# A change to a kernel

A Trainium2 kernel in raw Bass. Each change is traced through the code before it is run; then its result is given, and at the end why.

## The inputs

From the reference program:

~~~python
kernel_name = 'mk_conv_preact_d1_conv_nchw256_r4_c3fd2f'
_drawn_inputs = setup_inputs
def setup_inputs(seed: int=0):
    np.random.seed(seed)
    _w = jnp.asarray
    def _rec_inputs():
        import jax
        import jax.numpy as jnp
        _gk = jax.random.key(seed)
        x = -0.0001732 + 1 * jax.random.normal(jax.random.fold_in(_gk, 1), (8, 64, 48, 48), jnp.float32)
        return x
    x = _rec_inputs()
    def _L0_conv_setup():
        import jax, jax.numpy as jnp
        import numpy as np
        B, IN_C, OUT_C, K, S, H, W = (8, 64, 64, 3, 8, 48, 48)
        key = jax.random.key(seed)
        k1, k2, k3, k4, k5 = jax.random.split(key, 5)
        fan_in = IN_C * K * K
        return {'x': jax.random.normal(k1, (B, IN_C, H, W), jnp.float32), 'coupler_w': jax.random.normal(k2, (S, IN_C, 1, 1), jnp.float32) * 0.05, 'coupler_b': jax.random.normal(k3, (S,), jnp.float32) * 0.05, 'weight': jax.random.normal(k4, (OUT_C, IN_C, S, K, K), jnp.float32) * (1.0 / np.sqrt(fan_in)), 'bias': jax.random.normal(k5, (OUT_C,), jnp.float32) * 0.05}
    _L0_conv_all = _L0_conv_setup()
    _L0_conv_in = {k: v for k, v in _L0_conv_all.items() if k in ('coupler_w', 'coupler_b', 'weight', 'bias')}
    del _L0_conv_all
    return {'x': x, 'L0_conv_coupler_w': _L0_conv_in['coupler_w'], 'L0_conv_coupler_b': _L0_conv_in['coupler_b'], 'L0_conv_weight': _L0_conv_in['weight'], 'L0_conv_bias': _L0_conv_in['bias']}
def setup_inputs(seed=0):
    import zlib
    import numpy as np
    out = dict(_drawn_inputs(seed))
    spreads = {}
    factors = {'L0_conv_coupler_b': 3.982}
    for name, (base, spread) in spreads.items():
        noise = np.random.default_rng([zlib.crc32(name.encode()), seed]).standard_normal(out[name].shape)
        drawn = base * np.exp(spread * noise) if base else spread * noise
        out[name] = jnp.asarray(drawn.astype(out[name].dtype))
    for name, factor in factors.items():
        out[name] = (out[name] * factor).astype(out[name].dtype)
    return out
~~~

## The kernel

This version passes the check below. Parts that the changes do not touch are left out, as marked.

~~~python
from contextlib import ExitStack
from concourse import mybir
F32 = mybir.dt.float32
F16 = mybir.dt.float16
I32 = mybir.dt.int32
ALU = mybir.AluOpType
ACT = mybir.ActivationFunctionType
AX = mybir.AxisListType
P = 128
IMAGES, C, H, W = 8, 64, 48, 48
SETS, K = 8, 3
HW = H * W
ROUNDS = IMAGES // 2
PW = W // 2
PAIRS = H * PW
TPI = PAIRS // P
TILES = 2 * TPI
PADDED = (H + 2) * PW
N = SETS * C
POINTS = (1, 2, 0, 3)
NP = len(POINTS)
CHUNK = 384
CHUNKS = HW // CHUNK
LOADS = 3
EPS = 1e-5
# ... lines 26 to 45 stand in the diff
            return ctx.enter_context(nc.sbuf_tensor(name, shape, dt))
        def sem(name):
            return ctx.enter_context(nc.semaphore(name))
        w_raw = sb("w_raw", [P, K, K, N])
# ... lines 50 to 81 stand in the diff
        norm_scale = sb("norm_scale", [P, 1])
        v_pts = sb("v_pts", [P, NP, PAIRS])
        v_head = sb("v_head", [P, NP, PADDED], F16)
        v_tail = sb("v_tail", [P, NP, PADDED], F16)
        logit = sb("logit", [P, PIX, SETS])
        top = sb("top", [P, PIX])
        total = sb("total", [P, PIX])
        mix = sb("mix", [P, PIX, SETS])
        sel_next = sb("sel_next", [P, PIX * (SETS + 1)])
        sel_now = sb("sel_now", [P, PIX * (SETS + 1)])
        op = [sb(f"op{b}", [P, 2, NP, PADDED], F16) for b in range(2)]
        op_two = [sb(f"op_two{b}", [P, 2, PADDED], F16) for b in range(2)]
        m1_sb = sb("m1_sb", [P, LOOK, N])
        high = sb("high", [P, 2, SETS // 2, C])
        half = sb("half", [P, LOOK, 2, SETS // 2, C])
        quarter = sb("quarter", [P, 2, SETS // 4, C])
        mixed = sb("mixed", [P, 2, C])
        x_res = [sb(f"x_res{b}", [P, TPI, 2, C]) for b in range(2)]
        last_prod = sb("last_prod", [P, 2, SETS, C])
        last_quarter = sb("last_quarter", [P, 2, SETS // 4, C])
        last_mixed = sb("last_mixed", [P, 2, C])
        bias_part = sb("bias_part", [P, BIAS_TILES * 2, C])
        y_out = [sb(f"y_out{b}", [P, TPI, 2, C]) for b in range(2)]
        pair = [ctx.enter_context(nc.psum_tensor(f"pair{s}", [P, 2, N], F32)) for s in range(SETS_OF_BANKS)]
        side = ctx.enter_context(nc.psum_tensor("side", [P, N], F32))
        w_bank = ctx.enter_context(nc.psum_tensor("w_bank", [P, N], F32))
        logit_ps = side[:, 0:PIX * SETS]
# ... lines 109 to 126 stand in the diff
        x_ahead = sem("x_ahead")
# ... lines 128 to 136 stand in the diff
        logit_done = sem("logit_done")
        exp_done = sem("exp_done")
        sel_done = sem("sel_done")
        sel_copied = sem("sel_copied")
        ops_in = [[sem(f"ops_in{b}_{g}") for g in range(2)] for b in range(2)]
# ... lines 142 to 159 left out
        out_v = out.rearrange("(n b) t p k -> n b p t k", b=2)
        sel_now_parts, sel_next_parts = ((sel[:, 0:PIX * SETS].rearrange("p (q s) -> p q s", s=SETS),
                                          sel[:, PIX * SETS:PIX * (SETS + 1)]) for sel in (sel_now, sel_next))
# ... lines 163 to 177 stand in the diff
        block = ctx.enter_context(nc.Block())
        @block.sync
        def _(sp):
# ... lines 181 to 183 left out
            def fill_ops(b, g, m):
                lo, pts = C * b, slice(2 * g, 2 * g + 2)
                heads = v_head[lo:lo + C, pts, :]
                wait(h_done, m * NP + 2 * g + 2)
                sp.dma_start(op[b][0:C, :, pts, :], heads.unsqueeze(1).to_broadcast([C, 2, 2, PADDED])) \
                    .then_inc(ops_in[b][g], 16)
                sp.dma_start(op[b][C:P, 1, pts, 0:PAIRS], heads[:, :, PW:PW + PAIRS]).then_inc(ops_in[b][g], 16)
                if g == 0:
                    sp.dma_start(op_two[b][C:P, :, :], v_head[lo:lo + C, 1, :].unsqueeze(1).to_broadcast([C, 2, PADDED])) \
                        .then_inc(ops_in[b][g], 16)
                else:
                    sp.dma_start(op_two[b][0:C, :, :], heads).then_inc(ops_in[b][g], 16)
                wait(t_done, m * NP + 2 * g + 2)
                sp.dma_start(op[b][C:P, 0, pts, :], v_tail[lo:lo + C, pts, :]).then_inc(ops_in[b][g], 16)
# ... lines 198 to 203 left out
                wait(out_done, n * TILES + b * TPI + t1 + 1)
                sp.dma_start(out_v[n, b, :, t0:t1, :],
                             y_out[b][:, t0:t1, :, :].rearrange("p t a c -> p t (a c)")).then_inc(stored[b], 16)
# ... lines 207 to 216 stand in the diff
            def round_(n, more):
                wait(half_done, n * TILES + SETS_OF_BANKS)
                wait(out_done, n * TILES + 1)
# ... lines 220 to 223 left out
                if more:
# ... lines 225 to 241 left out
        def _(pe):
            def group_sums(m):
                if not isinstance(m, int) or m:
                    pe.wait_ge(prep, m * PREP_CHAIN)
                pe.wait_ge(prep, m * PREP_CHAIN + 2)
                nc.tensor.matmul(group_ps[:, 0:2], mean_mat[:, :], mean_var[:, :], start=True, stop=True)
                nc.tensor.matmul(group_ps[:, 2:3], diff_mat[:, :], mean_var[:, 0:1], start=True, stop=True) \
                    .then_inc(group_done, 1)
            def logits(m):
                pe.wait_ge(t_done, m * NP + 2)
                lg = logit_ps.rearrange("p (b t a s) -> p t a b s", b=2, t=TPI, a=2)
                for t in range(TPI):
# ... lines 254 to 278 stand in the diff
                pe.wait_ge(half_done, n * TILES + i + 1)
                point(b, a, t, pair[i % SETS_OF_BANKS][:, a, :], True, first).then_inc((m1_done, m2_done)[a], 1)
            def first_points(i, n):
                if i % TPI == 0:
                    pe.wait_ge(ops_in[i // TPI][0], (n + 1) * 16 * F_PARTS)
                for a in range(2):
                    first_point(i, a, n)
            def last_points(i, n):
                b, t, s = i // TPI, i % TPI, i % SETS_OF_BANKS
                if t == 0:
                    pe.wait_ge(ops_in[b][1], (n + 1) * 16 * F_PARTS)
# ... lines 290 to 292 left out
            def round_(n, more):
                for i in range(TILES):
# ... lines 295 to 297 left out
                    elif i >= TILES - 2 and more:
                        first_points(i + 2 - TILES, n + 1)
                    if more and i == 3:
                        group_sums(n + 1)
                    if more and i == 11:
                        logits(n + 1)
                if more:
                    first_points(2, n + 1)
# ... lines 306 to 321 stand in the diff
            for a in range(2):
                for i in range(2):
                    first_point(i, a, 0, i == 0)
            first_points(2, 0)
            with pe.Fori(0, ROUNDS - 1) as n:
                round_(n, True)
# ... lines 328 to 355 stand in the diff
                    act.wait_ge(m1_done, n * TILES + i + 1)
# ... lines 357 to 376 stand in the diff
            for b in range(2):
# ... lines 378 to 400 stand in the diff
            round_(ROUNDS - 2, True, False)
            round_(ROUNDS - 1, False, False)
        @block.vector
        def _(dve):
            def statistics(chunks):
                for k in chunks:
                    last = dve.bn_stats(stats[:, k, :], x_raw[:, k * CHUNK:(k + 1) * CHUNK])
                    if k == CHUNKS - 1:
                        last.then_inc(prep, 1)
            def aggregate(m):
                dve.wait_ge(prep, m * PREP_CHAIN + 1)
                dve.nop(nofuse=True)
# ... lines 413 to 436 stand in the diff
                                         cb_all[:, :].unsqueeze(1).to_broadcast([P, PIX, SETS]), ALU.mult, ALU.add) \
                    .then_inc(prep, 1)
            def maximum(m):
                dve.wait_ge(prep, m * PREP_CHAIN + 7)
                dve.tensor_reduce(top[:, :], logit[:, :, :], axis=AX.X, op=ALU.max).then_inc(prep, 1)
            def less_maximum(m):
                dve.wait_ge(prep, m * PREP_CHAIN + 8)
                dve.tensor_tensor(logit[:, :, :], logit[:, :, :], spread(top[:, :], SETS), ALU.subtract).then_inc(prep, 1)
            def add_up(m):
                dve.wait_ge(exp_done, m + 1)
                dve.tensor_reduce(total[:, :], mix[:, :, :], axis=AX.X, op=ALU.add).then_inc(prep, 1)
            def invert(m):
                dve.wait_ge(prep, m * PREP_CHAIN + 10)
                dve.reciprocal(total[:, :], total[:, :]).then_inc(prep, 1)
            def divide(m):
                dve.wait_ge(prep, m * PREP_CHAIN + 11)
                dve.tensor_tensor(logit[:, :, :], mix[:, :, :], spread(total[:, :], SETS), ALU.mult).then_inc(prep, 1)
            def add_up_again(m):
                dve.wait_ge(prep, m * PREP_CHAIN + 12)
                dve.tensor_reduce(top[:, :], logit[:, :, :], axis=AX.X, op=ALU.add).then_inc(prep, 1)
            def invert_again(m):
                dve.wait_ge(prep, m * PREP_CHAIN + 13)
                dve.reciprocal(top[:, :], top[:, :]).then_inc(prep, 1)
            def divide_again(m):
                dve.wait_ge(prep, m * PREP_CHAIN + 14)
                dve.tensor_tensor(mix[:, :, :], logit[:, :, :], spread(top[:, :], SETS), ALU.mult).then_inc(prep, 1)
            def selection(m, dst, signal):
                dve.wait_ge(prep, m * PREP_CHAIN + 15)
                dve.tensor_reduce(dst[1], mix[:, :, :], axis=AX.X, op=ALU.add).then_inc(prep, 1)
                dve.tensor_scalar(dst[0], mix[:, :, :], undo[:, 0:1], None, ALU.mult).then_inc(signal, 1)
            def seed(i, n, pixels=(0, 1)):
                plus, minus = (pair[i % SETS_OF_BANKS][:, a, :] for a in range(2))
                m1 = m1_sb[:, i % LOOK, :]
                if 0 in pixels:
                    dve.wait_ge(m2_done, n * TILES + i + 1)
                    dve.wait_ge(m1_copied, n * TILES + i + 1)
                    dve.tensor_tensor(plus, minus, m1, ALU.add).then_inc(seeded, 1)
                if 1 in pixels:
                    dve.tensor_tensor(minus, m1, minus, ALU.subtract).then_inc(seeded, 1)
# ... lines 476 to 479 left out
            def multiply(i, n):
                dve.wait_ge(half_done, n * TILES + i + SETS_OF_BANKS)
                dve.wait_ge(y_done, n * 2 * TILES + 2 * i + 2)
                dve.tensor_tensor(sets_of(i, 0), sets_of(i, 0), weights_of(i, 0), ALU.mult).then_inc(low_done, 1)
                dve.tensor_tensor(high[:, :, :, :], sets_of(i, SETS // 2), weights_of(i, SETS // 2), ALU.mult) \
                    .then_inc(high_done, 1)
            def halve(i, n):
# ... lines 487 to 489 left out
                dve.tensor_tensor(half[:, i % LOOK, :, :, :].rearrange("p a s c -> p a (s c)"),
                                  pair[i % SETS_OF_BANKS][:, :, 0:N // 2],
                                  high[:, :, :, :].rearrange("p a s c -> p a (s c)"), ALU.add).then_inc(half_done, 1)
            def last_tile(n):
# ... lines 494 to 499 left out
                def product(a):
                    dve.wait_ge(y_done, n * 2 * TILES + 2 * i + a + 1)
                    dve.tensor_tensor(last_prod[:, a, :, :],
                                      pair[i % SETS_OF_BANKS][:, a, :].rearrange("p (s c) -> p s c", c=C),
                                      spread(sel_w[:, 2 * i + a, :], C), ALU.mult).then_inc(last_steps[a], 1)
                def to_four(a):
                    dve.wait_ge(last_steps[a], 1)
                    dve.tensor_tensor(hf[:, a, :, :], last_prod[:, a, 0:SETS // 2, :],
                                      last_prod[:, a, SETS // 2:SETS, :], ALU.add).then_inc(last_steps[a], 1)
# ... lines 509 to 535 left out
            def round_(n, more):
                for i in range(TILES):
                    if i == 0:
                        dve.wait_ge(sel_copied, n + 1)
                    if i + 1 < TILES or more:
# ... lines 541 to 544 left out
                    if more and i == 0:
                        dve.wait_ge(x_ahead, (n + 1) * 16)
                        statistics(range(CHUNKS // 2))
                    if more and i == 1:
                        statistics(range(CHUNKS // 2, CHUNKS))
                    if more and i == 2:
                        aggregate(n + 1)
# ... lines 552 to 558 stand in the diff
                        less_maximum(n + 1)
                    if more and i == 14:
# ... lines 561 to 563 left out
                    if more and i == 15:
# ... lines 565 to 567 left out
                    if more and i == 16:
# ... lines 569 to 571 left out
                    elif more:
                        seed(i + 2 - TILES, n + 1)
                if more:
# ... lines 575 to 660 stand in the diff
            seed(1, 0, (1,))
            invert_again(0)
# ... lines 663 to 667 left out
        @block.gpsimd
        def _(pool):
# ... lines 670 to 693 stand in the diff
                t0, t1 = j * BIAS_TILES, (j + 1) * BIAS_TILES
                q0, q1 = 2 * (b * TPI + t0), 2 * (b * TPI + t1)
                pool.wait_ge(xb_done, done)
                pool.tensor_tensor(bias_part[:, :, :], bias_all[:, :].unsqueeze(1).to_broadcast([P, q1 - q0, C]),
                                   spread(sel_sum[:, q0:q1], C), ALU.mult).then_inc(bias_done, 1)
# ... lines 699 to 701 left out
                pool.tensor_tensor(xr, xr, bias_part[:, :, :], ALU.add).then_inc(xb_done, 1)
            def finish(i, n):
# ... lines 704 to 706 left out
                pool.tensor_tensor(quarter[:, :, :, :].rearrange("p a s c -> p a (s c)"),
                                   hf[:, :, 0:2, :].rearrange("p a s c -> p a (s c)"),
                                   hf[:, :, 2:4, :].rearrange("p a s c -> p a (s c)"), ALU.add).then_inc(half_used, 1)
                pool.wait_ge(half_used, n * TILES + i + 1 + LOOK)
                pool.tensor_tensor(mixed[:, :, :], quarter[:, :, 0, :], quarter[:, :, 1, :], ALU.add).then_inc(mixed_done, 1)
# ... lines 712 to 716 left out
                pool.tensor_tensor(y_out[b][:, t, :, :], mixed[:, :, :], x_res[b][:, t, :, :], ALU.add).then_inc(out_done, 1)
            def round_(n, more):
                input_and_bias(0, 0, n)
                for i in range(TILES):
# ... lines 721 to 726 left out
                    if more and i in POINTS_AT:
                        input_point(n + 1, POINTS_AT.index(i))
                    if more and i in TAILS_TILE:
                        input_tails(n + 1, TAILS_TILE.index(i))
            pool.memset(cw_pair[:, :, :], 0.0).then_inc(cleared, 1)
            pool.memset(minus_half[:, :], -0.5)
            pool.memset(ones[:, :], 1.0)
            for edge in (0, PW + PAIRS):
                pool.memset(v_head[:, :, edge:edge + PW], 0.0)
                last = pool.memset(v_tail[:, :, edge:edge + PW], 0.0)
            last.then_inc(ready, 1)
            pool.wait_ge(ready, 1)
            pool.memset(quarter[:, 0, 0, 0:1], 0.0).then_inc(half_used, LOOK)
# ... lines 740 to 766 stand in the diff
            round_(ROUNDS - 1, False)
def kernel(x, L0_conv_coupler_w, L0_conv_coupler_b, L0_conv_weight, L0_conv_bias):
    import numpy as np
    import concourse.bacc as bacc
    from concourse.bass_utils import run_bass_kernel_spmd
    x = np.asarray(x)
    x_pix = x.transpose(0, 2, 3, 1).reshape(IMAGES, TPI, P, 2 * C)
# ... lines 774 to 780 stand in the diff
        "weight": weight,
        "bias": np.asarray(L0_conv_bias),
        "coupler_w": np.asarray(L0_conv_coupler_w).reshape(SETS, C).T,
        "coupler_b": np.asarray(L0_conv_coupler_b),
        "matrices": matrices,
    }
    host = {name: np.ascontiguousarray(a) for name, a in host.items()}
# ... lines 788 to 793 left out
~~~

## The check

Each version is built for the chip and then run in the instruction-level simulator with its race detector on. The run must end, and the outputs must be finite and agree with the reference within bounds. A version can fail by a data race, a semaphore race, a deadlock, NaN or inf, wrong values, a read of memory that it has not written, or a refusal by the build. The simulator fills memory that was never written with NaN and refuses most reads of bytes that still belong to an earlier tile.

## Change 1, to the kernel above

~~~diff
--- before.py
+++ after.py
@@ -26,20 +26,22 @@
 X_SCALE = 512.0
 W_TOP = 2.0 ** 14
 TINY = 2.0 ** -100
-TAILS_AT = ((1, 3), (5, 5), (8, 10), (11, 13))
+W_TAILS_OF_POINT = ((3, 3), (5, 5), (7, 8), (9, 10))
 PIX = 2 * TILES
 LOOK = 2
 SETS_OF_BANKS = 3
 WARM = 8
-W_STEPS = 11
+W_STEPS = 8
 PREP_CHAIN = 16
 F_PARTS = 4
 BIAS_TILES = 3
 BIAS_PARTS = TPI // BIAS_TILES
 TAIL_PARTS = 2
-HEADS_AT = (9, 10, 13, 14)
-POINTS_AT = (6, 7, 10, 11)
-TAILS_TILE = (8, 9, 12, 13)
+POINTS_AT = (5, 6, 8, 9)
+HEADS_AT = (8, 9, 12, 13)
+TAILS_TILE = (7, 8, 11, 12)
+EDGES_AT = 10
+LOAD_AT = 14
 def program(nc, x, x_pix, weight, bias, coupler_w, coupler_b, matrices, out):
     with ExitStack() as ctx:
         def sb(name, shape, dt=F32):
@@ -50,32 +52,32 @@
         w_sum = sb("w_sum", [P, K, N])
         w_pts = sb("w_pts", [P, 2, K, N])
         w_head = sb("w_head", [P, NP, K, N], F16)
-        w_tail01 = sb("w_tail01", [P, NP, N], F16)
-        w_tail2 = sb("w_tail2", [P, NP, N], F16)
+        w_tail = sb("w_tail", [P, NP, 2, N], F16)
         w_max_part = sb("w_max_part", [P, K])
         w_max = sb("w_max", [P, 2])
-        w_pow2 = sb("w_pow2", [P, 2])
-        w_top = sb("w_top", [1, 2])
+        tiny = sb("tiny", [P, 2])
         magnitude = sb("magnitude", [P, 2])
         inverse = sb("inverse", [P, 2])
         scale = sb("scale", [P, 2])
         half_scale = sb("half_scale", [P, 2])
         minus_half_scale = sb("minus_half_scale", [P, 2])
         undo = sb("undo", [P, 2])
-        ones = sb("ones", [1, P])
+        ones = sb("ones", [P, P])
         ones_exp = sb("ones_exp", [1, 1])
         cw_pair = sb("cw_pair", [P, 2, SETS])
-        cw_pts = sb("cw_pts", [P, 2, 2, 2, 2 * SETS], F16)
+        cw_pts = sb("cw_pts", [P, 2, 3, 2 * SETS], F16)
         cb_all = sb("cb_all", [P, SETS])
         bias_all = sb("bias_all", [P, C])
-        mats = sb("mats", [P, 3, P])
-        mean_mat, diff_mat, ident = (mats[:, k, :] for k in range(3))
+        mats = sb("mats", [P, 2, P])
+        mean_mat, diff_mat = (mats[:, k, :] for k in range(2))
         minus_half = sb("minus_half", [P, 1])
         x_raw = sb("x_raw", [P, HW])
-        x_norm = sb("x_norm", [P, HW])
         stats = sb("stats", [P, CHUNKS, 6])
         mean_var = sb("mean_var", [P, 2])
         group = sb("group", [P, 3])
+        mean = group[:, 0:1]
+        twice_mean = sb("twice_mean", [P, 1])
+        shift = sb("shift", [P, 1])
         diff_sq = sb("diff_sq", [P, 1])
         var_eps = sb("var_eps", [P, 1])
         rstd = sb("rstd", [P, 1])
@@ -109,18 +111,19 @@
         group_ps = side[:, PIX * SETS:PIX * SETS + 3]
         mats_loaded = sem("mats_loaded")
         small_loaded = sem("small_loaded")
-        w_loaded = [sem(f"w_loaded{r}") for r in range(K)]
+        w_low = [sem(f"w_low{r}") for r in range(K)]
+        w_high = [sem(f"w_high{r}") for r in range(K)]
         ready = sem("ready")
         cleared = sem("cleared")
         w_bounds = sem("w_bounds")
         w_chain = sem("w_chain")
-        w_col = sem("w_col")
-        w_cast = sem("w_cast")
+        w_added = sem("w_added")
         w_sums = sem("w_sums")
         w_point1 = sem("w_point1")
         w_point2 = sem("w_point2")
-        w_heads = sem("w_heads")
+        w_heads = [sem(f"w_heads{k}") for k in range(NP)]
         w_tails = sem("w_tails")
+        w_minus = sem("w_minus")
         c_heads = sem("c_heads")
         c_tails = sem("c_tails")
         x_loaded = [sem(f"x_loaded{k}") for k in range(LOADS)]
@@ -128,9 +131,11 @@
         prep = sem("prep")
         group_done = sem("group_done")
         rstd_done = sem("rstd_done")
-        norm_done = sem("norm_done")
+        twice_done = sem("twice_done")
+        scale_ready = sem("scale_ready")
         v_done = sem("v_done")
-        late_points = sem("late_points")
+        v_first = [sem(f"v_first{k}") for k in range(NP)]
+        v_scaled = sem("v_scaled")
         edge_done = sem("edge_done")
         h_done = sem("h_done")
         t_done = sem("t_done")
@@ -163,15 +168,13 @@
         sel_w, sel_sum = sel_now_parts
         def spread(ap, n):
             return ap.unsqueeze(2).to_broadcast([P, ap.shape[1], n])
-        def v_count(m, k):
-            return k if isinstance(m, int) and m == 0 else m * NP - 2 + k
-        def point_operands(k):
-            even, odd = (x_norm[:, :].rearrange("p (q a) -> p q a", a=2)[:, :, a] for a in range(2))
-            e_rows, o_rows, v_rows = (v.rearrange("p (h w) -> p h w", w=PW) for v in (even, odd, v_pts[:, k, :]))
-            return ((v_pts[:, 0, :], even, odd),
-                    (v_pts[:, 1, :], odd, even),
-                    (v_rows[:, :, 1:PW], o_rows[:, :, 0:PW - 1], o_rows[:, :, 1:PW]),
-                    (v_rows[:, :, 0:PW - 1], e_rows[:, :, 1:PW], e_rows[:, :, 0:PW - 1]))[k]
+        def point_operands(k, rows=slice(0, H)):
+            even, odd = (x_raw[:, :].rearrange("p (h w a) -> p h w a", w=PW, a=2)[:, rows, :, a] for a in range(2))
+            v_rows = v_pts[:, k, :].rearrange("p (h w) -> p h w", w=PW)[:, rows, :]
+            return ((v_rows, even, odd),
+                    (v_rows, odd, even),
+                    (v_rows[:, :, 1:PW], odd[:, :, 0:PW - 1], odd[:, :, 1:PW]),
+                    (v_rows[:, :, 0:PW - 1], even[:, :, 1:PW], even[:, :, 0:PW - 1]))[k]
         def x_part(m, k):
             cols = slice(k * (HW // LOADS), (k + 1) * (HW // LOADS))
             return x_raw[:, cols], x_pair[m, :, cols]
@@ -207,10 +210,10 @@
             for k in range(LOADS):
                 sp.dma_start(*x_part(0, k)).then_inc(x_loaded[k], 16)
             sp.dma_start(mats[:, :, :], matrices).then_inc(mats_loaded, 16)
-            for r in range(K):
-                for half_p in range(2):
+            for half_p, loaded in ((0, w_low), (1, w_high)):
+                for r in range(K):
                     sp.dma_start(w_raw[C * half_p:C * half_p + C, r, :, :].rearrange("p b n -> p (b n)"),
-                                 weight[:, r, :]).then_inc(w_loaded[r], 16)
+                                 weight[:, r, :]).then_inc(loaded[r], 16)
             fill_ops(0, 0, 0)
             fill_ops(0, 1, 0)
             load_res(0, 0)
@@ -254,25 +257,27 @@
                     at = slice(PW + t * P, PW + (t + 1) * P)
                     parts = [(v, k, c) for k in range(2) for v, c in ((v_head, 0), (v_head, 1), (v_tail, 0))]
                     for n, (v, k, c) in enumerate(parts):
-                        last = nc.tensor.matmul(lg[:, t, :, :, :], v[:, k, at], cw_pts[:, k, c, :, :],
+                        last = nc.tensor.matmul(lg[:, t, :, :, :], v[:, k, at], cw_pts[:, c, 1 - k:3 - k, :],
                                                 start=n == 0, stop=n == len(parts) - 1)
                 last.then_inc(logit_done, 1)
             def point(b, j, t, dst, fresh, first=False):
                 at = t * P
-                if first:
-                    pe.wait_ge(w_heads, j + 1)
                 for r in range(K):
+                    if first and (j == 0 or r == 0):
+                        pe.wait_ge(w_heads[j], r + 1)
                     nc.tensor.matmul(dst, op[b][:, 0, j, at + r * PW:at + r * PW + P], w_head[:, j, r, :],
                                      start=fresh and r == 0, stop=False, skip_group_check=True)
                 if first:
-                    pe.wait_ge(w_tails, TAILS_AT[j][0])
+                    pe.wait_ge(w_tails, W_TAILS_OF_POINT[j][0])
+                    if j == 3:
+                        pe.wait_ge(w_minus, 1)
                 after = slice(at + 2 * PW, at + 2 * PW + P)
                 if j != 1:
-                    nc.tensor.matmul(dst, op[b][:, 0, j, after] if j == 0 else op_two[b][:, j - 2, after], w_tail2[:, j, :],
+                    nc.tensor.matmul(dst, op[b][:, 0, j, after] if j == 0 else op_two[b][:, j - 2, after], w_tail[:, j, 1, :],
                                      start=False, stop=False, skip_group_check=True)
                 if first:
-                    pe.wait_ge(w_tails, TAILS_AT[j][1])
-                return nc.tensor.matmul(dst, op[b][:, 1, j, at:at + P], w_tail01[:, j, :],
+                    pe.wait_ge(w_tails, W_TAILS_OF_POINT[j][1])
+                return nc.tensor.matmul(dst, op[b][:, 1, j, at:at + P], w_tail[:, j, 0, :],
                                         start=False, stop=True, skip_group_check=True)
             def first_point(i, a, n, first=False):
                 b, t = i // TPI, i % TPI
@@ -306,16 +311,13 @@
             pe.wait_ge(mats_loaded, 16)
             group_sums(0)
             pe.wait_ge(ready, 1)
-            pe.wait_ge(w_chain, 4)
-            for k in range(2):
-                last = nc.tensor.matmul(w_bank[0:1, k * P:(k + 1) * P], w_pow2[:, k:k + 1], ident[:, :], start=True, stop=True)
-            last.then_inc(w_col, 1)
-            pe.wait_ge(w_chain, 5)
-            nc.tensor.matmul(w_bank[:, 2 * P:2 * P + 2], ones[0:1, :], w_top[0:1, :], start=True, stop=True).then_inc(w_cast, 1)
+            pe.wait_ge(w_chain, 2)
+            nc.tensor.matmul(w_bank[:, 0:2], ones[:, :], tiny[:, :], start=True, stop=False)
+            nc.tensor.matmul(w_bank[:, 0:2], ones[:, :], w_max[:, :], start=False, stop=True).then_inc(w_added, 1)
             pe.wait_ge(h_done, 1)
-            pe.wait_ge(w_chain, 6)
+            pe.wait_ge(w_chain, 3)
             for k in range(WARM):
-                nc.tensor.matmul(w_bank[:, :], v_head[:, 0, 0:P], v_head[:, 0, 0:N], start=True, stop=True)
+                nc.tensor.matmul(w_bank[:, :], v_head[:, 1, 0:P], v_head[:, 1, 0:N], start=True, stop=True)
             pe.wait_ge(c_tails, 1)
             logits(0)
             pe.wait_ge(ops_in[0][0], 16 * F_PARTS)
@@ -328,28 +330,47 @@
             round_(ROUNDS - 1, False)
         @block.scalar
         def _(act):
-            def input_heads(m, k, first=False):
-                if first and k >= 2:
-                    act.wait_ge(late_points, k - 1)
-                else:
-                    act.wait_ge(v_done, v_count(m, k + 1))
+            def edge(m, k):
+                v_rows = v_pts[:, k, :].rearrange("p (h w) -> p h w", w=PW)
+                x_rows = x_raw[:, :].rearrange("p (h w a) -> p h w a", w=PW, a=2)
+                col, a = ((0, 1), (PW - 1, 0))[k - 2]
+                act.activation(v_rows[:, :, col:col + 1], x_rows[:, :, col:col + 1, a], ACT.Identity,
+                               bias=mean[:, 0:1], scale=-1.0).then_inc(edge_done, 1)
+            def edges(m):
+                act.wait_ge(scale_ready, m + 1)
+                act.wait_ge(t_done, m * NP)
+                for k in range(2, NP):
+                    edge(m, k)
+            def scaled_point(m, k):
+                act.wait_ge(scale_ready, m + 1)
+                act.wait_ge(v_done, (m - 1) * NP + k + 1)
                 if k >= 2:
-                    v_rows = v_pts[:, k, :].rearrange("p (h w) -> p h w", w=PW)
-                    x_rows = x_norm[:, :].rearrange("p (h w a) -> p h w a", w=PW, a=2)
-                    col, a = ((0, 1), (PW - 1, 0))[k - 2]
-                    act.activation(v_rows[:, :, col:col + 1], x_rows[:, :, col:col + 1, a], ACT.Copy, scale=-1.0) \
-                        .then_inc(edge_done, 1)
                     act.wait_ge(edge_done, m * 2 + k - 1)
-                if not first:
-                    for b in range(2):
-                        act.wait_ge(ops_in[b][k // 2], m * 16 * F_PARTS)
-                    act.wait_ge(logit_done, m)
+                act.activation(v_pts[:, k, :], v_pts[:, k, :], ACT.Identity, bias=shift[:, 0:1] if k == 0 else 0.0,
+                               scale=norm_scale[:, 0:1]).then_inc(v_scaled, 1)
+            def input_heads(m, k):
+                act.wait_ge(v_scaled, (m - 1) * NP + k + 1)
+                for b in range(2):
+                    act.wait_ge(ops_in[b][k // 2], m * 16 * F_PARTS)
+                act.wait_ge(logit_done, m)
                 act.activation(v_head[:, k, PW:PW + PAIRS], v_pts[:, k, :], ACT.Copy).then_inc(h_done, 1)
+            def first_heads(k):
+                act.wait_ge(scale_ready, 1)
+                act.wait_ge(v_first[k], LOADS if k == 1 else 1)
+                if k >= 2:
+                    edge(0, k)
+                    act.wait_ge(edge_done, k - 1)
+                act.activation(v_head[:, k, PW:PW + PAIRS], v_pts[:, k, :], ACT.Copy, scale=norm_scale[:, 0:1]).then_inc(h_done, 1)
             def exponentials(m):
                 act.wait_ge(prep, m * PREP_CHAIN + 9)
                 act.activation(mix[:, :, :], logit[:, :, :], ACT.Exp).then_inc(exp_done, 1)
             def load_ahead(m):
-                act.wait_ge(norm_done, m)
+                act.wait_ge(edge_done, m * 2)
+                if isinstance(m, int) and m == 1:
+                    for k in range(NP):
+                        act.wait_ge(v_first[k], LOADS if k == 1 else 1)
+                else:
+                    act.wait_ge(v_done, (m - 1) * NP)
                 act.dma_start(x_raw[:, :], x_pair[m, :, :]).then_inc(x_ahead, 16)
             def round_(n, more, ahead):
                 for i in range(TILES):
@@ -357,20 +378,29 @@
                     act.wait_ge(seeded, n * 2 * TILES + 2 * i + 2)
                     act.activation(m1_sb[:, i % LOOK, :], pair[i % SETS_OF_BANKS][:, 0, :], ACT.Copy) \
                         .then_inc(m1_copied, 1)
+                    if more and i == EDGES_AT:
+                        edges(n + 1)
                     if more and i in HEADS_AT:
+                        scaled_point(n + 1, HEADS_AT.index(i))
                         input_heads(n + 1, HEADS_AT.index(i))
-                    if ahead and i == 11:
+                    if ahead and i == LOAD_AT:
                         load_ahead(n + 2)
                     if more and i == 15:
                         exponentials(n + 1)
-            def w_heads_of(k):
+            def w_heads_of(k, rows=slice(0, K)):
                 if k == 0:
-                    act.wait_ge(w_point1, K)
+                    act.wait_ge(w_point1, rows.stop)
                 if k == 1:
                     act.wait_ge(w_point2, 1)
-                src = w_pts[:, k, :, :] if k < 2 else w_raw[:, :, 2 * (k - 2), :]
-                act.activation(w_head[:, k, :, :], src, ACT.Copy,
-                               scale=half_scale[:, 0:1] if k < 2 else scale[:, 0:1]).then_inc(w_heads, 1)
+                src = w_pts[:, k, rows, :] if k < 2 else w_raw[:, rows, 2 * (k - 2), :]
+                act.activation(w_head[:, k, rows, :], src, ACT.Copy,
+                               scale=half_scale[:, 0:1] if k < 2 else scale[:, 0:1]).then_inc(w_heads[k], 1)
+            def bound_of(r):
+                act.wait_ge(w_low[r], 16)
+                if r:
+                    act.wait_ge(w_bounds, r)
+                act.activation(w_pts[0:C, 1, :, :], w_raw[0:C, r, :, :], ACT.Abs, accum_out=w_max_part[0:C, r:r + 1]) \
+                    .then_inc(w_bounds, 1)
             act.dma_start(bias_all[:, :], bias.partition_broadcast(P)).then_inc(small_loaded, 16)
             act.dma_start(cb_all[:, :], coupler_b.partition_broadcast(P)).then_inc(small_loaded, 16)
             act.wait_ge(cleared, 1)
@@ -378,23 +408,23 @@
                 act.dma_start(cw_pair[C * b:C * b + C, b, :], coupler_w).then_inc(small_loaded, 16)
             act.wait_ge(ready, 1)
             act.activation(ones_exp[:, :], ones[0:1, 0:1], ACT.Exp)
-            for r in range(K):
-                if r == K - 1:
-                    input_heads(0, 0, True)
-                act.wait_ge(w_loaded[r], 16 * 2)
-                if r:
-                    act.wait_ge(w_bounds, r)
-                act.activation(w_pts[:, 1, :, :], w_raw[:, r, :, :], ACT.Abs, accum_out=w_max_part[:, r:r + 1]) \
-                    .then_inc(w_bounds, 1)
-            input_heads(0, 1, True)
+            bound_of(0)
+            bound_of(1)
+            first_heads(1)
+            bound_of(2)
+            first_heads(0)
+            act.wait_ge(w_chain, W_STEPS)
+            w_heads_of(0, slice(0, 1))
+            first_heads(2)
+            w_heads_of(0, slice(1, 2))
+            first_heads(3)
+            w_heads_of(0, slice(2, 3))
+            w_heads_of(1)
+            w_heads_of(2)
+            act.wait_ge(w_tails, 6)
+            act.activation(w_tail[C:P, 3, 1, :], w_tail[C:P, 2, 1, :], ACT.Copy, scale=-1.0).then_inc(w_minus, 1)
+            w_heads_of(3)
             load_ahead(1)
-            act.wait_ge(w_chain, W_STEPS)
-            w_heads_of(0)
-            w_heads_of(1)
-            input_heads(0, 2, True)
-            input_heads(0, 3, True)
-            w_heads_of(2)
-            w_heads_of(3)
             exponentials(0)
             with act.Fori(0, ROUNDS - 2) as n:
                 round_(n, True, True)
@@ -413,24 +443,19 @@
                 dve.bn_aggr(mean_var[:, :], stats[:, :, :]).then_inc(prep, 1)
             def group_variance(m):
                 dve.wait_ge(group_done, m + 1)
+                dve.wait_ge(edge_done, m * 2)
                 dve.tensor_copy(group[:, :], group_ps).then_inc(prep, 1)
                 dve.wait_ge(prep, m * PREP_CHAIN + 3)
-                dve.tensor_tensor(diff_sq[:, :], group[:, 2:3], group[:, 2:3], ALU.mult).then_inc(prep, 1)
+                dve.tensor_tensor(diff_sq[:, :], group_ps[:, 2:3], group[:, 2:3], ALU.mult).then_inc(prep, 1)
                 dve.wait_ge(prep, m * PREP_CHAIN + 4)
-                dve.scalar_tensor_tensor(var_eps[:, :], group[:, 1:2], EPS, diff_sq[:, :], ALU.add, ALU.add).then_inc(prep, 1)
-            def normalise(m, first=False):
+                dve.scalar_tensor_tensor(var_eps[:, :], group_ps[:, 1:2], EPS, diff_sq[:, :], ALU.add, ALU.add).then_inc(prep, 1)
+            def scale_and_shift(m):
                 dve.wait_ge(rstd_done, m + 1)
+                dve.wait_ge(h_done, m * NP)
                 dve.tensor_scalar(norm_scale[:, :], rstd[:, :], X_SCALE, None, ALU.mult).then_inc(prep, 1)
                 dve.wait_ge(prep, m * PREP_CHAIN + 6)
-                if not first:
-                    dve.wait_ge(v_done, v_count(m, 0))
-                    dve.wait_ge(edge_done, m * 2)
-                dve.tensor_scalar(x_norm[:, :], x_raw[:, :], group[:, 0:1], norm_scale[:, 0:1],
-                                  ALU.subtract, ALU.mult).then_inc(norm_done, 1)
-            def input_point(k):
-                dve.wait_ge(norm_done, 1)
-                v_out, left, right = point_operands(k)
-                dve.tensor_tensor(v_out, left, right, ALU.add if k == 0 else ALU.subtract).then_inc(v_done, 1)
+                dve.scalar_tensor_tensor(shift[:, :], mean[:, :], -2.0, norm_scale[:, :], ALU.mult, ALU.mult) \
+                    .then_inc(scale_ready, 1)
             def with_bias(m):
                 dve.wait_ge(logit_done, m + 1)
                 dve.scalar_tensor_tensor(logit[:, :, :], logit_ps.rearrange("p (q s) -> p q s", s=SETS), undo[:, 1:2],
@@ -552,7 +577,7 @@
                     if more and i == 4:
                         group_variance(n + 1)
                     if more and i == 5:
-                        normalise(n + 1)
+                        scale_and_shift(n + 1)
                     if more and i == 12:
                         with_bias(n + 1)
                         maximum(n + 1)
@@ -575,86 +600,112 @@
                     take_selection(n + 1)
             dve.memset(diff_sq[:, :], 0.0).then_inc(seeded, 2 * LOOK)
             dve.memset(var_eps[:, :], 0.0).then_inc(half_done, SETS_OF_BANKS)
-            def w_tails_of(k, parts=(0, 1, 2)):
-                src = w_pts[:, k, :, :] if k < 2 else w_raw[:, :, 2 * (k - 2), :]
-                for part in parts:
-                    if part == 0:
-                        dve.wait_ge(w_heads, k + 1)
-                    lo, hi, r, tail = ((0, P if k == 0 else C, 2, w_tail2), (0, C, 0, w_tail01), (C, P, 1, w_tail01))[part]
-                    by = half_scale[lo:hi, 0:1] if k < 2 else scale[lo:hi, 0:1]
-                    dve.scalar_tensor_tensor(tail[lo:hi, k, :], src[lo:hi, r, :], by, w_head[lo:hi, k, r, :],
-                                             ALU.mult, ALU.subtract).then_inc(w_tails, 1)
+            def first_point_tails():
+                for r, lo, hi, slot in ((0, 0, C, 0), (1, C, P, 0), (2, 0, P, 1)):
+                    dve.wait_ge(w_heads[0], r + 1)
+                    dve.scalar_tensor_tensor(w_tail[lo:hi, 0, slot, :], w_pts[lo:hi, 0, r, :], half_scale[lo:hi, 0:1],
+                                             w_head[lo:hi, 0, r, :], ALU.mult, ALU.subtract).then_inc(w_tails, 1)
             def second_point_tails():
-                dve.wait_ge(w_heads, 2)
-                for r, lo, hi in ((0, 0, C), (1, C, P)):
-                    dve.scalar_tensor_tensor(w_tail01[lo:hi, 1, :], w_pts[lo:hi, 1, r, :], half_scale[lo:hi, 0:1],
+                dve.wait_ge(w_heads[1], 1)
+                for r, lo, hi, k, slot in ((0, 0, C, 1, 0), (1, C, P, 1, 0), (2, C, P, 2, 1)):
+                    dve.scalar_tensor_tensor(w_tail[lo:hi, k, slot, :], w_pts[lo:hi, 1, r, :], half_scale[lo:hi, 0:1],
                                              w_head[lo:hi, 1, r, :], ALU.mult, ALU.subtract).then_inc(w_tails, 1)
-                for k, by, op1 in ((2, half_scale, ALU.subtract), (3, minus_half_scale, ALU.add)):
-                    dve.scalar_tensor_tensor(w_tail2[C:P, k, :], w_pts[C:P, 1, 2, :], by[C:P, 0:1], w_head[C:P, 1, 2, :],
-                                             ALU.mult, op1).then_inc(w_tails, 1)
+            def last_point_tails(k, part):
+                dve.wait_ge(w_heads[k], 1)
+                src = w_raw[:, :, 2 * (k - 2), :]
+                if part == 0:
+                    dve.scalar_tensor_tensor(w_tail[0:C, k, :, :], src[0:C, 0:K:2, :], scale[0:C, 0:1],
+                                             w_head[0:C, k, 0:K:2, :], ALU.mult, ALU.subtract).then_inc(w_tails, 1)
+                else:
+                    dve.scalar_tensor_tensor(w_tail[C:P, k, 0, :], src[C:P, 1, :], scale[C:P, 0:1],
+                                             w_head[C:P, k, 1, :], ALU.mult, ALU.subtract).then_inc(w_tails, 1)
             def coupler_parts():
                 cw = cw_pair[:, :, :].rearrange("p b s -> p (b s)")
-                parts = ((0, 0, half_scale), (0, 1, half_scale), (1, 0, minus_half_scale), (1, 1, half_scale))
+                cw_two = cw.unsqueeze(1).to_broadcast([P, 2, 2 * SETS])
                 dve.wait_ge(w_chain, W_STEPS)
-                for k, a, by in parts:
-                    last = dve.tensor_scalar(cw_pts[:, k, 0, a, :], cw, by[:, 1:2], None, ALU.mult)
-                last.then_inc(c_heads, 1)
+                dve.tensor_scalar(cw_pts[:, 0, 1:3, :], cw_two, half_scale[:, 1:2], None, ALU.mult)
+                dve.tensor_scalar(cw_pts[:, 0, 0, :], cw, minus_half_scale[:, 1:2], None, ALU.mult).then_inc(c_heads, 1)
                 dve.wait_ge(c_heads, 1)
-                for k, a, by in parts:
-                    last = dve.scalar_tensor_tensor(cw_pts[:, k, 1, a, :], cw, by[:, 1:2], cw_pts[:, k, 0, a, :],
-                                                    ALU.mult, ALU.subtract)
-                last.then_inc(c_tails, 1)
-            def input_tails_of(k):
-                dve.wait_ge(h_done, k + 1)
-                dve.tensor_tensor(v_tail[:, k, PW:PW + PAIRS], v_pts[:, k, :], v_head[:, k, PW:PW + PAIRS],
-                                  ALU.subtract).then_inc(t_done, 1)
+                dve.scalar_tensor_tensor(cw_pts[:, 1, 1:3, :], cw_two, half_scale[:, 1:2], cw_pts[:, 0, 1:3, :],
+                                         ALU.mult, ALU.subtract)
+                dve.scalar_tensor_tensor(cw_pts[:, 1, 0, :], cw, minus_half_scale[:, 1:2], cw_pts[:, 0, 0, :],
+                                         ALU.mult, ALU.subtract).then_inc(c_tails, 1)
+            def first_input_point():
+                v_out, even, odd = point_operands(0)
+                dve.wait_ge(twice_done, 1)
+                dve.scalar_tensor_tensor(v_out, even, twice_mean[:, 0:1], odd, ALU.subtract, ALU.add).then_inc(v_first[0], 1)
+            def fourth_input_point():
+                v_out, left, right = point_operands(3)
+                dve.tensor_tensor(v_out, left, right, ALU.subtract).then_inc(v_first[3], 1)
+            def input_tails_of(k, nth):
+                dve.wait_ge(h_done, nth)
+                dve.scalar_tensor_tensor(v_tail[:, k, PW:PW + PAIRS], v_pts[:, k, :], norm_scale[:, 0:1],
+                                         v_head[:, k, PW:PW + PAIRS], ALU.mult, ALU.subtract).then_inc(t_done, 1)
+            def kernel_sum(r):
+                dve.wait_ge(w_high[r], 16)
+                dve.wait_ge(w_low[r], 16)
+                dve.tensor_tensor(w_sum[:, r, :], w_raw[:, r, 0, :], w_raw[:, r, 2, :], ALU.add).then_inc(w_sums, 1)
+            def kernel_point1(r):
+                dve.wait_ge(w_sums, r + 1)
+                dve.tensor_tensor(w_pts[:, 0, r, :], w_sum[:, r, :], w_raw[:, r, 1, :], ALU.add).then_inc(w_point1, 1)
+            def kernel_point2():
+                dve.wait_ge(w_sums, K)
+                dve.wait_ge(w_bounds, K)
+                dve.tensor_tensor(w_pts[:, 1, :, :], w_sum[:, :, :], w_raw[:, :, 1, :], ALU.subtract).then_inc(w_point2, 1)
+            def weight_bound():
+                dve.wait_ge(w_bounds, K)
+                dve.tensor_reduce(w_max[0:C, 0:1], w_max_part[0:C, :], axis=AX.X, op=ALU.max).then_inc(w_chain, 1)
+            def scales():
+                dve.wait_ge(w_added, 1)
+                dve.tensor_scalar(magnitude[:, :].bitcast(I32), w_bank[:, 0:2].bitcast(I32), 0x7F800000, None,
+                                  ALU.bitwise_and).then_inc(w_chain, 1)
+                dve.wait_ge(w_chain, 3)
+                dve.reciprocal(inverse[:, :], magnitude[:, :]).then_inc(w_chain, 1)
+                dve.tensor_scalar(undo[:, :], magnitude[:, :], 1.0 / (W_TOP * X_SCALE), None, ALU.mult).then_inc(w_chain, 1)
+                dve.wait_ge(w_chain, 4)
+                for dst, by in ((half_scale, W_TOP / 2), (minus_half_scale, -W_TOP / 2), (scale, W_TOP)):
+                    dve.tensor_scalar(dst[:, :], inverse[:, :], by, None, ALU.mult).then_inc(w_chain, 1)
+            dve.memset(tiny[:, :], TINY)
+            dve.memset(w_max[C:P, 0:1], 0.0).then_inc(cleared, 1)
             for j in range(LOADS):
                 dve.wait_ge(x_loaded[j], 16)
                 statistics(range(j * CHUNKS // LOADS, (j + 1) * CHUNKS // LOADS))
             aggregate(0)
-            group_variance(0)
             dve.wait_ge(small_loaded, 16 * 4)
+            dve.wait_ge(cleared, 2)
             dve.tensor_reduce(w_max[:, 1:2], cw_pair[:, :, :].rearrange("p b s -> p (b s)"), axis=AX.X, op=ALU.max,
                               apply_absolute_value=True).then_inc(w_chain, 1)
-            normalise(0, True)
-            for k in range(2):
-                input_point(k)
-            dve.wait_ge(ready, 1)
-            input_tails_of(0)
-            dve.wait_ge(w_bounds, K)
-            dve.tensor_reduce(w_max[:, 0:1], w_max_part[:, :], axis=AX.X, op=ALU.max).then_inc(w_chain, 1)
-            dve.wait_ge(w_chain, 2)
-            dve.tensor_scalar(w_max[:, :], w_max[:, :], TINY, None, ALU.max).then_inc(w_chain, 1)
-            dve.wait_ge(w_chain, 3)
-            dve.tensor_scalar(w_pow2[:, :].bitcast(I32), w_max[:, :].bitcast(I32), 0x7F800000, None,
-                              ALU.bitwise_and).then_inc(w_chain, 1)
-            dve.wait_ge(w_sums, K)
-            dve.tensor_tensor(w_pts[:, 1, :, :], w_sum[:, :, :], w_raw[:, :, 1, :], ALU.subtract).then_inc(w_point2, 1)
-            dve.wait_ge(w_col, 1)
-            dve.tensor_reduce(w_top[0:1, :], w_bank[0:1, 0:2 * P].rearrange("p (k q) -> p k q", k=2), axis=AX.X,
-                              op=ALU.max).then_inc(w_chain, 1)
-            input_tails_of(1)
-            dve.wait_ge(w_cast, 1)
-            dve.tensor_copy(magnitude[:, :], w_bank[:, 2 * P:2 * P + 2]).then_inc(w_chain, 1)
-            dve.wait_ge(w_chain, 6)
-            dve.reciprocal(inverse[:, :], magnitude[:, :]).then_inc(w_chain, 1)
-            dve.tensor_scalar(undo[:, :], magnitude[:, :], 1.0 / (W_TOP * X_SCALE), None, ALU.mult).then_inc(w_chain, 1)
-            dve.wait_ge(w_chain, 7)
-            for dst, by in ((half_scale, W_TOP / 2), (minus_half_scale, -W_TOP / 2), (scale, W_TOP)):
-                dve.tensor_scalar(dst[:, :], inverse[:, :], by, None, ALU.mult).then_inc(w_chain, 1)
+            group_variance(0)
+            dve.tensor_scalar(twice_mean[:, :], group_ps[:, 0:1], 2.0, None, ALU.mult).then_inc(twice_done, 1)
+            scale_and_shift(0)
+            first_input_point()
+            fourth_input_point()
+            input_tails_of(1, 1)
+            weight_bound()
+            kernel_sum(0)
+            kernel_point1(0)
+            scales()
+            input_tails_of(0, 2)
             coupler_parts()
-            w_tails_of(0)
+            kernel_sum(1)
+            kernel_point1(1)
+            input_tails_of(2, 3)
+            kernel_sum(2)
+            kernel_point1(2)
+            kernel_point2()
+            first_point_tails()
+            input_tails_of(3, 4)
             second_point_tails()
             with_bias(0)
             maximum(0)
             less_maximum(0)
-            w_tails_of(2)
-            w_tails_of(3, (0,))
+            last_point_tails(2, 0)
+            last_point_tails(2, 1)
             seed(0, 0)
             add_up(0)
-            w_tails_of(3, (1,))
+            last_point_tails(3, 0)
             invert(0)
-            w_tails_of(3, (2,))
+            last_point_tails(3, 1)
             divide(0)
             seed(1, 0, (0,))
             add_up_again(0)
@@ -670,24 +721,25 @@
             def inverse_deviation(m):
                 pool.wait_ge(prep, m * PREP_CHAIN + 5)
                 pool.tensor_tensor(rstd[:, :], var_eps[:, :], minus_half[:, :], ALU.pow).then_inc(rstd_done, 1)
-            def input_tails(m, k, first=False):
+            def input_tails(m, k):
                 pool.wait_ge(h_done, m * NP + k + 1)
-                if first:
-                    pool.wait_ge(t_done, k)
-                for b in range(0 if first else 2):
+                for b in range(2):
                     pool.wait_ge(ops_in[b][k // 2], m * 16 * F_PARTS)
-                if not first:
-                    pool.wait_ge(logit_done, m)
+                pool.wait_ge(logit_done, m)
                 for part in range(TAIL_PARTS):
                     lo, hi = part * (PAIRS // TAIL_PARTS), (part + 1) * (PAIRS // TAIL_PARTS)
                     last = pool.tensor_tensor(v_tail[:, k, PW + lo:PW + hi], v_pts[:, k, lo:hi],
                                               v_head[:, k, PW + lo:PW + hi], ALU.subtract)
                 last.then_inc(t_done, 1)
             def input_point(m, k):
-                pool.wait_ge(norm_done, m + 1)
-                pool.wait_ge(t_done, m * NP - NP + k + 1)
+                pool.wait_ge(x_ahead, m * 16)
+                pool.wait_ge(t_done, m * NP - NP + 2 * (k // 2) + 2)
                 v_out, left, right = point_operands(k)
                 pool.tensor_tensor(v_out, left, right, ALU.add if k == 0 else ALU.subtract).then_inc(v_done, 1)
+            def raw_point(k, j):
+                rows = slice(j * (H // LOADS), (j + 1) * (H // LOADS))
+                v_out, left, right = point_operands(k, rows)
+                pool.tensor_tensor(v_out, left, right, ALU.subtract).then_inc(v_first[k], 1)
             def input_and_bias(b, j, n):
                 pool.wait_ge(sel_copied, n + 1)
                 done = (n * 2 + b) * BIAS_PARTS + j
@@ -740,27 +792,12 @@
             pool.memset(mixed[:, 0, 0:1], 0.0).then_inc(out_done, 1)
             for b in range(2):
                 pool.memset(y_out[b][:, 0, 0, 0:1], 0.0).then_inc(stored[b], 16)
-            def kernel_sum(r):
-                pool.wait_ge(w_loaded[r], 16 * 2)
-                pool.tensor_tensor(w_sum[:, r, :], w_raw[:, r, 0, :], w_raw[:, r, 2, :], ALU.add).then_inc(w_sums, 1)
-            def kernel_point1(r):
-                pool.wait_ge(w_sums, r + 1)
-                pool.tensor_tensor(w_pts[:, 0, r, :], w_sum[:, r, :], w_raw[:, r, 1, :], ALU.add).then_inc(w_point1, 1)
+            for j in range(LOADS):
+                pool.wait_ge(x_loaded[j], 16)
+                raw_point(1, j)
             inverse_deviation(0)
-            kernel_sum(0)
-            kernel_sum(1)
-            kernel_point1(0)
-            kernel_sum(2)
-            kernel_point1(1)
-            kernel_point1(2)
-            def late_point(k):
-                pool.wait_ge(norm_done, 1)
-                v_out, left, right = point_operands(k)
-                pool.tensor_tensor(v_out, left, right, ALU.subtract).then_inc(late_points, 1)
-            for k in range(2, NP):
-                late_point(k)
-            for k in range(2, NP):
-                input_tails(0, k, True)
+            v_out, left, right = point_operands(2)
+            pool.tensor_tensor(v_out, left, right, ALU.subtract).then_inc(v_first[2], 1)
             pool.wait_ge(small_loaded, 16 * 4)
             with pool.Fori(0, ROUNDS - 1) as n:
                 round_(n, True)
@@ -774,7 +811,7 @@
     weight = np.asarray(L0_conv_weight).transpose(1, 3, 4, 2, 0).reshape(C, K, K * N)
     same_group = np.kron(np.eye(P // 2, dtype=np.float32), np.ones((2, 2), np.float32))
     eye = np.eye(P, dtype=np.float32)
-    matrices = np.stack([0.5 * same_group, eye - 0.5 * same_group, eye], axis=1)
+    matrices = np.stack([0.5 * same_group, eye - 0.5 * same_group], axis=1)
     host = {
         "x": x,
         "x_pix": x_pix,
~~~

### Trace

1. The diff, in order.
 - Constants: `W_STEPS` 11→8, new tile slots (`POINTS_AT`, `HEADS_AT`, `TAILS_TILE`, `EDGES_AT`, `LOAD_AT`) and `W_TAILS_OF_POINT`.
 - Buffers: `w_tail01`/`w_tail2` merge into `w_tail`; `tiny`, `twice_mean` and `shift` are new; `x_norm`, `w_pow2` and `w_top` go; `ones` grows to [P, P]; `cw_pts` and `mats` change shape.
 - Semaphores: `w_low`/`w_high`, `w_added`, a `w_heads` list, `w_minus`, `twice_done`, `scale_ready`, `v_first`, `v_scaled`.
 - `point_operands` reads `x_raw`; the weight DMAs load all low halves, then all high halves.
 - PE: coupler operand indices, `point` waits, a ones-matmul sum in `w_bank`, warm-up on point 1.
 - ACT: edges, in-place scaling, first heads, bounds over the low half only.
 - DVE: group variance from PSUM, shift, tails, kernel sums, scales, two new memsets, new start-up order.
 - Pool: raw points at start-up, later points from `x_raw`; kernel sums leave.
 - Host: `eye` leaves `matrices`.

2. Weight scale. `bound_of` accumulates |w| over 1536 elements on 64 partitions, and the ones matmul sums 64 such values. With weights near 0.042, a partition gives about 51 and the sum about 3300, so the exponent mask gives 2048. `scale` is then 16384/2048 = 8 and head values are near 0.3. Does fp16 lose the tail? The residual is about 1e-4, with a subnormal step near 6e-8, so relative error stays near 1e-7. The `tiny` matmul keeps the sum positive, and `undo` uses the same power of two. This closes.

3. The `w_chain` count: coupler reduce 1, `weight_bound` 2, magnitude 3, reciprocal 4, undo 5, three scales 8. PE waits 2 before reading `w_max`. The warm-up waits 3, so the read of `w_bank` is over before it is overwritten. All increments come from DVE. `W_STEPS` = 8 agrees.

4. `w_tails`: first point 1..3, second point 4..6, point 2 gives 7 and 8, point 3 gives 9 and 10. Pairs (3,3), (5,5), (7,8), (9,10) match. Slot 1 of point 2 in rows C:P is the sixth increment, covered by 7. Slot 1 of point 3 in rows C:P is written by ACT under `w_minus`, and `point` waits for it at j = 3. `w_heads[0]` reaches 3, one per row, and PE waits r+1. Closed.

5. Start-up order, as a cycle check. Pool does three `raw_point` calls, then `inverse_deviation(0)`, which needs `prep` 5 from DVE. DVE's `scale_and_shift(0)` needs `rstd_done`. ACT does bounds 0 and 1, then `first_heads(1)` on `scale_ready`; DVE's `input_tails_of(1, 1)` follows `h_done` 1. ACT then does bound 2, so `weight_bound` proceeds, PE sums, and `scales` runs. `first_heads(0)` gives `h_done` 2. ACT's row heads wait `w_point1` 1, 2, 3, and each kernel sum stands ahead of the DVE wait that depends on that head. ACT's `w_tails` 6 comes after `w_heads[1]`, which `second_point_tails` needs. No cycle appears.

6. `h_done` is now raised in order 1, 0, 2, 3. `fill_ops` for g = 0 waits 2, which is points 1 and 0; `t_done` 2 is the same pair, as in `logits`. Order within the pair does not matter.

7. Steady rounds, m = 1. Pool points at tiles 5 and 6 wait `x_ahead` 16 and `t_done` 2, then 2; the later two wait 4. ACT scales in place after `v_done` 1..4, heads follow `v_scaled`, and Pool tails follow `h_done`. Edges wait `t_done` 4 before overwriting `v_pts`. `load_ahead(2)` waits `edge_done` 4 and `v_done` 4, so the readers of `x_raw` have finished. `norm_scale` and `shift` are rewritten after `h_done` 4. `group` is rewritten after `edge_done` 2. Closed.

8. Operand legality. `diff_sq` reads `group_ps` once from PSUM and `group` from SBUF; the Trainium skill (PSUM page) permits at most one PSUM tensor input on VectorE, and this has one. The pointer scalars `norm_scale` and `mean` are [P, 1] SBUF.

9. The new memsets. DVE: `dve.memset(tiny[:, :], TINY)`, then `dve.memset(w_max[C:P, 0:1], 0.0).then_inc(cleared, 1)`. Who else raises `cleared`? Pool does: `pool.memset(cw_pair[:, :, :], 0.0).then_inc(cleared, 1)`. DVE later waits `dve.wait_ge(cleared, 2)`, a total that needs both. The other waiter is ACT, unchanged: `act.wait_ge(cleared, 1)`, directly before its DMAs of `coupler_w` into `cw_pair[C * b:C * b + C, b, :]`.

10. Does that wait still name Pool's memset? Before the change `cleared` had one printed increment, so reaching 1 meant `cw_pair` was zeroed. Now two increments of 1 come from two engines. If DVE's `w_max` memset ends first, the value is 1 with Pool's memset perhaps unfinished, and ACT issues DMAs into the same bytes. Could something order the two? DVE's memsets of `diff_sq`, `var_eps`, `tiny` and `w_max` have no printed wait before them on that queue, and Pool's `cw_pair` memset waits on nothing printed. The Trainium skill (architecture page) says the engines run in parallel and meet only through semaphores. ACT's earlier instructions are two DMA starts, which wait for neither memset, and `act.wait_ge(ready, 1)` stands after the `cw_pair` DMAs, so it is too late. The question stays open in the kernel's disfavour: a wait for 1 that either increment can meet.

11. Consequence: late zeros could erase coupler weights, a data race on `cw_pair` under one ordering. In the likely timing Pool's first memset finishes ahead of DVE's fourth, so values may well be right. The ambiguity of the wait exists on every schedule.

12. Other shared counters. `t_done` is raised by DVE to 4 and by Pool afterwards, Pool being gated through `h_done` of round 1, which follows the first round's work. `v_done` is raised by Pool only, and `v_first[k]` has one engine per k. `w_low` and `w_high` each have one DMA. `small_loaded` is waited at its total. None shares `cleared`'s shape.

13. Weighing: arithmetic, counts, ordering and liveness close elsewhere. The fault is the second increment of `cleared` against ACT's unchanged wait for 1. The data race on `cw_pair` is its possible result; the semaphore ambiguity is certain and is met at the start of the run. The forecast is a semaphore race.

Verdict before the run: it fails with a semaphore race (chance of passing: 5 in 100).

### Result

The version failed with a semaphore race.

~~~text
SemaphoreRace: Activation (I-1348) waits for semaphore $109 cleared >= 1, which can be met by Pool (I-2511) (incremented it to 1) and also by DVE (I-1766) (incremented it to 2): on hardware the wait may pass after either.
~~~

## Trying a fix

Steps 9 and 10 found this. Activation I-1348 is the wait for `cleared` >= 1 before the `cw_pair` DMAs; Pool I-2511 is the `cw_pair` memset and DVE I-1766 the added `w_max` memset. DVE's memset needs its own semaphore, leaving `cleared` to Pool alone.

~~~diff
--- before.py
+++ after.py
@@ -116,4 +116,5 @@
         ready = sem("ready")
         cleared = sem("cleared")
+        w_max_cleared = sem("w_max_cleared")
         w_bounds = sem("w_bounds")
         w_chain = sem("w_chain")
@@ -667,5 +668,5 @@
                     dve.tensor_scalar(dst[:, :], inverse[:, :], by, None, ALU.mult).then_inc(w_chain, 1)
             dve.memset(tiny[:, :], TINY)
-            dve.memset(w_max[C:P, 0:1], 0.0).then_inc(cleared, 1)
+            dve.memset(w_max[C:P, 0:1], 0.0).then_inc(w_max_cleared, 1)
             for j in range(LOADS):
                 dve.wait_ge(x_loaded[j], 16)
@@ -673,5 +674,5 @@
             aggregate(0)
             dve.wait_ge(small_loaded, 16 * 4)
-            dve.wait_ge(cleared, 2)
+            dve.wait_ge(w_max_cleared, 1)
             dve.tensor_reduce(w_max[:, 1:2], cw_pair[:, :, :].rearrange("p b s -> p (b s)"), axis=AX.X, op=ALU.max,
                               apply_absolute_value=True).then_inc(w_chain, 1)
~~~

`cleared` again has one printed increment, so ACT's wait names Pool's memset. DVE still waits for its own memset before `w_chain` 1, and `small_loaded` at 64 orders `cw_pair` behind Pool's memset and the DMAs. One more semaphore is a small risk. The other printed shared counters recount cleanly; a second fault hidden by this early stop is the main risk. Chance of passing: 80 in 100.

The patched version passed the check.

The pass confirms that the message is gone and that no second fault stood behind it in this check; the patched version was not run on a chip. The patch cures the fault: `cleared` has Pool's increment alone, and nothing of the change is given up. DVE's own memset keeps its wait through `w_max_cleared`, and `small_loaded` at 64 still covers `cw_pair`. Raising ACT's wait to 2 would also do, with more order than needed.

## Why change 1 failed

A wait for a count names a particular write only if the count cannot be reached without that write. The rule follows from `wait_ge` testing a total, whoever raised it. Before the change, Pool's memset carried the one printed increment of `cleared`, so ACT's wait for 1 could mean nothing else.

A run on the chip could give wrong values. The Trainium skill's architecture page says engines run in parallel and synchronise only through semaphores. If DVE's memset ended first, ACT could start the `coupler_w` DMAs while Pool was still zeroing `cw_pair`, and late zeros could erase coupler weights. That order is not run.

The trace in hindsight. The forecast before the first run was right, and steps 9 and 10 decided it. The message agrees with step 11's guess that Pool would come first, in this run, and settles step 10's open question. The possible data race on `cw_pair` was not reported and is not run. Step 3 checked PE's wait for `w_max` but did not name the write of `tiny`, which carries no increment of its own. The patched version leaves it so and passed, with the `w_max` memset behind it on DVE carrying the increment.

To carry over. When a change adds an increment from another engine to an existing semaphore, recheck every old wait on it: a wait below the new total no longer shows that a particular write is done, unless the count still cannot be reached without that write, or the added increment is ordered after that wait or after the increments that the wait counted.
